# A change to a kernel

A Trainium2 kernel in raw Bass. Each change is traced through the code before it is run; then its result is given, and at the end why.

## The inputs

From the reference program:

~~~python
kernel_name = 'mk_perceiver_d2_seqx_r8_84b3c4'
~~~

The reference program's inputs, by name, type and shape:

~~~text
x: float32 [1, 64, 128]
ctx_768: float32 [1, 6272, 96]
mask_BxS_bf1: bool [1, 64]
mask_BxS2_bf1: bool [1, 6272]
L0_xattn_Wq: float32 [128, 128]
L0_xattn_Wk: float32 [96, 128]
L0_xattn_Wv: float32 [96, 128]
L0_xattn_W_film_in: float32 [128, 256]
L0_xattn_b_film_in: float32 [256]
L0_xattn_W_film_out: float32 [128, 256]
L0_xattn_b_film_out: float32 [256]
L0_xattn_g_norm_in: float32 [128]
L0_xattn_b_norm_in: float32 [128]
L0_xattn_g_norm_out: float32 [128]
L0_xattn_b_norm_out: float32 [128]
L0_xattn_g_ffn: float32 [128]
L0_xattn_b_ffn: float32 [128]
L0_xattn_W1: float32 [128, 512]
L0_xattn_b1: float32 [512]
L0_xattn_W2: float32 [512, 128]
L0_xattn_b2: float32 [128]
L0_xattn_log_dt: float32 [128]
L0_xattn_A_re: float32 [128, 64]
L0_xattn_A_im: float32 [128, 64]
L0_xattn_C_re: float32 [128, 64]
L0_xattn_C_im: float32 [128, 64]
L0_xattn_D_skip: float32 [128]
L0_xattn_mod_gate: float32 []
L0_attn_gate_w1: float32 [128, 32]
L0_attn_gate_b1: float32 [32]
L0_attn_gate_w2: float32 [32, 32]
L0_attn_gate_b2: float32 [32]
L0_attn_U_w: float32 [128, 32]
L0_attn_V_w: float32 [128, 32]
L0_attn_conv_w: float32 [128, 3]
L0_attn_out_w: float32 [32, 128]
L0_attn_out_b: float32 [128]
L0_ffn_gate_w: float32 [8, 128]
L0_ffn_gate_b: float32 [8]
L0_ffn_w1: float32 [8, 128, 512]
L0_ffn_b1: float32 [8, 512]
L0_ffn_w2: float32 [8, 512, 128]
L0_ffn_b2: float32 [8, 128]
L0_ffn_sw1: float32 [128, 512]
L0_ffn_sb1: float32 [512]
L0_ffn_sw2: float32 [512, 128]
L0_ffn_sb2: float32 [128]
L1_xattn_Wq: float32 [128, 128]
L1_xattn_bq: float32 [128]
L1_xattn_Wk: float32 [96, 128]
L1_xattn_bk: float32 [128]
L1_xattn_Wv: float32 [96, 128]
L1_xattn_bv: float32 [128]
L1_xattn_Wo: float32 [128, 128]
L1_xattn_bo: float32 [128]
L1_xattn_scale: float32 [1]
L1_attn_q_proj_weight: float32 [128, 128]
L1_attn_k_proj_weight: float32 [128, 128]
L1_attn_v_proj_weight: float32 [128, 128]
L1_attn_o_proj_weight: float32 [128, 128]
L1_ffn_Wr: float32 [128, 8]
L1_ffn_norm_w: float32 [8, 128]
L1_ffn_Wg: float32 [8, 128, 256]
L1_ffn_Wu: float32 [8, 128, 256]
L1_ffn_Wd: float32 [8, 256, 128]
L1_ffn_f_norm: float32 [128]
L1_ffn_fWg: float32 [128, 64]
L1_ffn_fWu: float32 [128, 64]
L1_ffn_fWd: float32 [64, 128]
~~~

## The kernel

This version passes the check below. Parts that the changes do not touch are left out, as marked.

~~~python
from contextlib import ExitStack
import concourse.bass as bass
import numpy as np
from concourse import mybir
F32 = mybir.dt.float32
BF16 = mybir.dt.bfloat16
U8 = mybir.dt.uint8
I32 = mybir.dt.int32
U32 = mybir.dt.uint32
ALU = mybir.AluOpType
ACT = mybir.ActivationFunctionType
AX_X = mybir.AxisListType.X
T, D, G, DC = 64, 128, 6272, 96
P = 128
NC = G // P
KA = DC + 2
H0, DH0 = 4, 32
H1, DH1 = 16, 8
TOPK = 32
NEG = -1e30
FREQ = T + 1
RA = RB = 8
# ... lines 23 to 27 left out
NQ = H1 // SQ
GROUPS = [list(range(g, min(g + 4, NC))) for g in range(0, NC, 4)]
RING = 4
SLICE = 7
NSL = NC // SLICE
BANK = 512
SB0 = [(s, min(BANK, G - s)) for s in range(0, G, BANK)]
TWO_PI = 6.2831850
# ... lines 36 to 41 stand in the diff
BLOB_S = {"a_re": (P, D), "a_im": (P, D), "c_re": (P, D), "c_im": (P, D), "log_dt": (P, D),
          "turn0": (P, 1), "mask_h1": (P, H1)}
BLOB_M = {"film_w": (D, 4 * D), "wvT0": (D, DC), "g_in": (T, D), "b_in": (T, D), "g_out": (T, D), "b_out": (T, D),
          "gate": (P, 1), "sel_t": (P, T), "dft_x": (T, 2 * FREQ),
          "idft": (FREQ, 3 * T), "g_ffn": (D, 1), "b_ffn": (D, 1), "w1": (D, 4 * D), "b1T": (P, 4),
          "w2": (P, 4 * D), "eye_tri": (T, 2 * T), "gw1": (D, 32), "gb1": (32, 1), "gw2": (32, 32), "gb2": (32, 1),
          "u_w": (D, 32), "v_w": (D, 32), "conv": (D, 3), "out_w": (32, D), "iota8": (T, 8)}
BLOB_L = {"rgT": (D, 8), "moe_b1T": (P, 36),
          "wq1": (D, D), "wkT1": (D, KA), "wv1": (KA, D), "bq1": (D, 1), "scale1": (P, 1), "wo1": (P, NQ * D),
          "mask_q": (P, SQ), "sel_r": (P, P), "wk1": (KA, D), "rep_q": (P, KS), "wqT2": (D, D), "wkT2": (D, D), "wvT2": (D, D), "woT2": (D, D),
          "causal": (T, T), "mask_p": (P, 2), "wr": (D, 8), "norm_wT": (D, 8)}
BLOBS = {"blob_a": BLOB_A, "blob_s": BLOB_S, "blob_m": BLOB_M, "blob_l": BLOB_L}
ROWS = {0: {"film_b": 4 * D, "film_1": 4 * D, "out_b": D}, 32: {"moe_b2": 9 * D},
        64: {"e_mask": KA, "b2": D, "d_skip": D, "rb": 8, "bo1": D}}
ROWS_WIDTH = max(sum(t.values()) for t in ROWS.values())
def width(table):
    return sum(c for _, c in table.values())
def offsets(table):
    at, out = 0, {}
    for name, (r, c) in table.items():
        out[name] = (r, at, c)
        at += c
    return out
# ... lines 65 to 77 stand in the diff
q1_ps q1_bd qq1_ps qq1_bf ctx_bf v1_ps v1_sb
max_ps max_used negm1 fix_ps qq_fixed s1_ps p_ready pv_done acc_used z_part zt_ps o_ready y1_ps
qk2_ps q2_sb k2_bd v2_ps v2_bd s2_ps d2_ready p2_ready pT_ps pT_sb o2_ps o2_ready y2_ps
r6_ready h6_sb rt6_ps l6_max l6_exp e6_up_ps e6_gelu e6_gu e6_y_ps out_ready
# ... lines 82 to 85 left out
def perceiver_kernel(nc, dram, out):
    with ExitStack() as ctx:
        def sb(name, shape, dt=F32):
            return ctx.enter_context(nc.sbuf_tensor(name, shape, dt))
        S = {n: ctx.enter_context(nc.semaphore(n)) for n in SEMAPHORES}
        stack_ld = [ctx.enter_context(nc.semaphore(f"stack_ld{i}")) for i in range(2)]
        ld_ctxT = [ctx.enter_context(nc.semaphore(f"ld_ctxT{i}")) for i in range(4)]
        blob = {n: sb(n, [P, width(t)]) for n, t in BLOBS.items()}
        W = {}
        for bn, table in BLOBS.items():
            for n, (r, at, c) in offsets(table).items():
                W[n] = blob[bn][0:r, at:at + c]
# ... lines 98 to 103 left out
        onec = sb("onec", [P, 4 * T])
        one_at = {n: onec[part:part + 1, :] for part, table in ROWS.items() for n in table}
        ctxT = sb("ctxT", [P, G])
        ctxn = sb("ctxn", [P, NC * DC])
        scores = sb("scores", [P, 2 * G])
        late = sb("late", [P, G])
# ... lines 110 to 116 stand in the diff
                 late[:, 0:G // 2].bitcast(BF16)]
        kstack = [t[0:KS, a:a + G // 2].bitcast(BF16) for t, a in ((ctxn, 0), (moe_w1, 0), (ctxT, 0), (ctxT, G // 2))]
        e_gu = scores[:, G:G + 8 * 4 * P]
        e_dn = scores[:, G + 8 * 4 * P:G + 8 * 4 * P + 8 * 2 * D]
        gmask = ctxn[DC:DC + 1, 0:G // 4].bitcast(U8)
        tmask = sb("tmask", [P, 1], U8)
        st = sb("st", [T, 6]); mv = sb("mv", [T, 2]); ve = sb("ve", [T, 1]); rstd = sb("rstd", [T, 1])
        mhalf = sb("mhalf", [P, 1])
        x0 = sb("x0", [T, D]); xin = sb("xin", [T, D]); x0T = sb("x0T", [P, T])
        qq0 = sb("qq0", [KA, H0 * T])
        top = sb("top", [P, 2, TOPK])
# ... lines 128 to 134 stand in the diff
        xt2 = sb("xt2", [T, D]); nt = sb("nt", [T, D])
        nt2 = sb("nt2", [T, D]); x1 = sb("x1", [T, D]); uT = sb("uT", [P, T + 2])
        cumT = sb("cumT", [P, T]); g1 = sb("g1", [32, T]); ub = sb("ub", [32, T]); us = sb("us", [32, T])
        ge2 = sb("ge2", [32, T]); ge3 = sb("ge3", [32, T]); ge4 = sb("ge4", [32, T]); gpre = sb("gpre", [32, T]); rpre = sb("rpre", [T, 8])
# ... lines 139 to 144 left out
        mx = sb("mx", [P, 8, len(SB0)]); nm = sb("nm", [P, 8, 2])
        x4 = sb("x4", [T, D]); n4T = sb("n4T", [P, 2, T])
        q2 = sb("q2", [P, T]); m2 = sb("m2", [T, H1]); s2 = sb("s2", [T, H1])
        i2 = sb("i2", [T, H1]); ooT = sb("ooT", [P, T])
# ... lines 149 to 152 left out
        def carve(region, parts, *shapes):
            at, tiles = 0, []
            for shape in shapes:
                n = int(np.prod(shape))
                t = region[0:parts, at:at + n]
                if len(shape) > 1:
                    names = "abc"[:len(shape)]
                    t = t.rearrange(f"p ({' '.join(names)}) -> p {' '.join(names)}",
                                    **{k: v for k, v in zip(names, shape)})
                tiles.append(t)
                at += n
            assert at <= region.shape[1], (at, region.shape)
# ... lines 165 to 172 stand in the diff
        pre0, hid0, pab = carve(mid, P, (4 * T,), (4 * T,), (4 * D,))
        pa = pab[0:FREQ, 0:2 * D].rearrange("p (c d) -> p c d", c=2)
        pb = pab[0:FREQ, 2 * D:4 * D].rearrange("p (c d) -> p c d", c=2)
        y1 = xm
        pre, = carve(mid, P, (2, BANK))
        hid, krest = carve(probs, P, (9 * 4 * T,), (2, BANK))
        qbd, om = carve(ctxn[:, G // 2:], P, (H1, T), (2, SQ * T))
        qq1b_all, qst_all = carve(moe_w1[:, G // 2:], P, (H1 * T // 2,), (H1 * T // 2,))
        qrest, = carve(mid, P, (H1 * T,))
        qq1b, qst = qq1b_all[0:KA, :].bitcast(BF16), qst_all[0:KS, :].bitcast(BF16)
        o1, z1, zi, o2 = carve(mid, P, (NQ, T), (NQ, T), (NQ, T), (NQ, T))
# ... lines 184 to 195 stand in the diff
        @block.sync
# ... lines 197 to 210 stand in the diff
            sp.wait_ge(S["mask_row"], 4)
# ... lines 212 to 218 stand in the diff
            sp.dma_start(moe_w2, dram["moe_w2"]).then_inc(S["ld_w2"], 16)
            for m in range(H1 // 2):
                j = m // 2
                if m == 0:
                    sp.wait_ge(S["moe_y_ps"], 9)
                    sp.wait_ge(S["k_low"], len(SB0))
                elif m == 2:
                    sp.wait_ge(S["v1_ps"], len(SB0))
                    sp.wait_ge(S["ctx_bf"], 4)
                elif m % 2 == 0:
                    sp.wait_ge(S["s1_ps"], len(GROUPS) * (j - 1))
                slot = kstack[m % 4]
                if m < 4:
                    sp.dma_start(slot[48:64, :], dram["fill"][0:16, :].bitcast(BF16)).then_inc(stack_ld[j % 2], 16)
                    sp.dma_start(slot[SHIFT_ROW:SHIFT_ROW + 1, :], dram["fill"][16:17, :].bitcast(BF16)).then_inc(stack_ld[j % 2], 16)
                for row, kp, _ in STACK:
                    sp.dma_start(slot[row:row + PAIR, :], kpart[kp][PAIR * m:PAIR * (m + 1), :]).then_inc(stack_ld[j % 2], 16)
            sp.wait_ge(stack_ld[0], stack_count(2))
            sp.wait_ge(stack_ld[1], stack_count(3))
            sp.dma_start(e_gu, dram["e_gu"]).then_inc(S["ld_gu"], 16)
            sp.dma_start(e_dn, dram["e_dn"]).then_inc(S["ld_down"], 16)
            sp.wait_ge(S["out_ready"], 1)
            sp.dma_start(out, acc[:, 3, :]).then_inc(S["out_stored"], 16)
            sp.wait_ge(S["out_stored"], 16)
        @block.gpsimd
        def _(pool):
            chain = [0]
            def link(ins):
                chain[0] += 1
                ins.then_inc(S["pool_chain"], 1)
                pool.wait_ge(S["pool_chain"], chain[0])
            def rsqrt(n):
                pool.wait_ge(S["var_ready"], n)
# ... lines 252 to 271 stand in the diff
            tt(sar[:, :], sdt[:, :], W["a_re"], ALU.mult).then_inc(S["s4_theta"], 1)
            link(tt(sth[:, :], sdt[:, :], W["a_im"], ALU.mult))
            link(nc.gpsimd.tensor_scalar(stt_[:, :], sth[:, :], 1.0 / (2.0 * np.pi), 0.0, ALU.mult, ALU.add))
            for l in range(8):
                nc.gpsimd.tensor_scalar(turns[:, l, :], stt_[:, :], float(RB * l), 0.25, ALU.mult, ALU.add)
# ... lines 277 to 282 stand in the diff
            pool.wait_ge(S["s4_z"], 1)
            link(tt(g4[:, 4, :], smore[:, 0, :], smore[:, 1, :], ALU.mult))
            link(tt(g4[:, 5, :], smore[:, 0, :], smore[:, 2, :], ALU.mult))
            link(nc.gpsimd.tensor_scalar(g4[:, 6, :], g4[:, 4, :], 1.0, -1.0, ALU.mult, ALU.add))
            link(tt(g4[:, 7, :], g4[:, 6, :], W["a_re"], ALU.mult))
            link(tt(g4[:, 8, :], g4[:, 5, :], W["a_im"], ALU.mult))
            link(tt(g4[:, 9, :], g4[:, 7, :], g4[:, 8, :], ALU.add))
            link(tt(g4[:, 7, :], g4[:, 5, :], W["a_re"], ALU.mult))
            link(tt(g4[:, 8, :], g4[:, 6, :], W["a_im"], ALU.mult))
            link(tt(g4[:, 10, :], g4[:, 7, :], g4[:, 8, :], ALU.subtract))
            pool.wait_ge(S["s4_gain"], 1)
            link(tt(g4[:, 9, :], g4[:, 9, :], g4[:, 3, :], ALU.mult))
            link(tt(g4[:, 10, :], g4[:, 10, :], g4[:, 3, :], ALU.mult))
            link(tt(g4[:, 11, :], W["c_re"], g4[:, 9, :], ALU.mult))
            link(tt(g4[:, 12, :], W["c_im"], g4[:, 10, :], ALU.mult))
            link(tt(g4[:, 13, :], g4[:, 11, :], g4[:, 12, :], ALU.subtract))
            link(tt(g4[:, 11, :], W["c_re"], g4[:, 10, :], ALU.mult))
            link(tt(g4[:, 12, :], W["c_im"], g4[:, 9, :], ALU.mult))
            link(tt(g4[:, 14, :], g4[:, 11, :], g4[:, 12, :], ALU.add))
            nc.gpsimd.tensor_scalar(g4[0:64, 0, :], g4[0:64, 13, :], 2.0, 0.0, ALU.mult, ALU.add)
            nc.gpsimd.tensor_scalar(g4[64:128, 0, :], g4[64:128, 14, :], -2.0, 0.0, ALU.mult, ALU.add)
            nc.gpsimd.tensor_scalar(g4[0:64, 1, :], g4[0:64, 14, :], -2.0, 0.0, ALU.mult, ALU.add)
            link(nc.gpsimd.tensor_scalar(g4[64:128, 1, :], g4[64:128, 13, :], -2.0, 0.0, ALU.mult, ALU.add))
            pool.wait_ge(S["s4_sin"], 1)
            pool.wait_ge(S["s4_mag"], 1)
            al = g4[:, 0:1, :].to_broadcast([P, 8, D])
            be = g4[:, 1:2, :].to_broadcast([P, 8, D])
# ... lines 310 to 312 left out
            tt(s4p[:, :, :].rearrange("p d l -> p l d"), kint[:, 16:24, :], mags[:, 0:8, :], ALU.mult).then_inc(S["s4_pq"], 1)
            tt(s4q[:, :, :].rearrange("p d l -> p l d"), turns[:, 16:24, :], mags[:, 8:16, :], ALU.mult).then_inc(S["s4_pq"], 1)
            pool.wait_ge(S["ld_m"], 16)
# ... lines 316 to 321 stand in the diff
                a, b = ctx_cuts[i], ctx_cuts[i + 1]
                pool.wait_ge(ld_ctxT[i], 16)
                nc.gpsimd.tensor_scalar(ctx_bf[:, a:b], ctxT[0:KA, a:b], 1.0, 0.0, ALU.mult, ALU.add).then_inc(S["ctx_bf"], 1)
            def key_low(n):
                s, w = SB0[n]
                pool.wait_ge(S["k_mid"], n + 1)
                tt(kpart[2][:, s:s + w], krest[:, n % 2, 0:w], kpart[1][:, s:s + w], ALU.subtract).then_inc(S["k_low"], 1)
            done = 0
            for norm, keys in K_LOW:
                for n in range(done, keys):
                    key_low(n)
                if norm:
                    rsqrt(norm)
                done = keys
            for n in range(7, 11):
                rsqrt(n)
        @block.scalar
        def _(act):
            chain = [0]
            def link(ins):
                chain[0] += 1
                ins.then_inc(S["act_chain"], 1)
                act.wait_ge(S["act_chain"], chain[0])
# ... lines 345 to 350 stand in the diff
                last = A_(mags[:, 8 + l, :], sar[:, :], ACT.Exp, scale=float(l))
            link(A_(smore[:, 0, :], sar[:, :], ACT.Exp))
            last.then_inc(S["s4_mag"], 1)
            def evac_scores(n):
# ... lines 355 to 366 stand in the diff
                A_(ztop[:, k, :], top[:, k, :], ACT.Exp, bias=negm0[:, k:k + 1], accum_out=z0[:, k:k + 1])\
# ... lines 368 to 378 stand in the diff
                    if s >= 2:
                        act.wait_ge(S["slice_used"], s - 1)
                    slot = (s % 2) * 2 + k
# ... lines 382 to 391 stand in the diff
                s, w = SB0[n]
                act.wait_ge(S["k_ps"], n + 1)
                A_(kpart[0][:, s:s + w], A[:, n % 4, 0:w], ACT.Copy).then_inc(S["k_hi"], 1)
            def key_mid(n):
                s, w = SB0[n]
                act.wait_ge(S["k_rest"], n + 1)
                A_(kpart[1][:, s:s + w], krest[:, n % 2, 0:w], ACT.Copy).then_inc(S["k_mid"], 1)
# ... lines 399 to 406 left out
            A_(hid0[:, :], pre0[:, :], ACT.Gelu).then_inc(S["gelu0_ready"], 1)
# ... lines 408 to 410 left out
            A_(ge2[:, :], gpre[:, :], ACT.Exp, scale=-1.0).then_inc(S["g2_exp"], 1)
            keys_at("gla")
            act.wait_ge(S["route_pre"], 1)
            A_(rex[:, :], rpre[:, :], ACT.Exp, scale=-1.0).then_inc(S["route_exp"], 1)
            keys_at("moe")
            key_mid(len(SB0) - 1)
            for p in range(5):
                act.wait_ge(S["moe_pre"], p + 1)
                w = BANK if p < 4 else 256
                A_(hid[:, p * BANK:p * BANK + w], pre[:, p % 2, 0:w], ACT.Gelu).then_inc(S["moe_gelu"], 1)
            for b in range(V_GAP):
                act.wait_ge(S["v1_ps"], b + 1)
                A_(v1[:, 4 * b * D:(4 * b + 4) * D], B[b % 2][:, :], ACT.Copy).then_inc(S["v1_sb"], 1)
            act.wait_ge(S["qst_ps"], 1)
            A_(qst[:, :], A[0:KS, 2:4, :].rearrange("p a b -> p (a b)"), ACT.Copy).then_inc(S["qst_hi"], 1)
            act.wait_ge(S["qst_rest"], 1)
            A_(qst[64:KS, :], qrest[64:KS, :], ACT.Copy).then_inc(S["qst_mid"], 1)
            for b in range(V_GAP, 13):
                act.wait_ge(S["v1_ps"], b + 1)
                n = min(4, NC - 4 * b)
                A_(v1[:, 4 * b * D:(4 * b + n) * D], B[b % 2][:, 0:n * D], ACT.Copy).then_inc(S["v1_sb"], 1)
# ... lines 432 to 443 left out
            A_(p2[:, :, :], d2[:, :, :], ACT.Exp).then_inc(S["p2_ready"], 1)
            act.wait_ge(S["l6_max"], 1)
            A_(ex6[:, :], B[3][0:T, 0:8], ACT.Exp, bias=nm6[:, :], accum_out=z6[:, :]).then_inc(S["l6_exp"], 1)
            for p in range(4):
                act.wait_ge(S["e6_up_ps"], p + 1)
                src = A[:, p, :].rearrange("p (e u f t) -> p e u f t", e=2, u=2, f=2)[:, :, 0, :, :]
                A_(gl6[:, 2 * p:2 * p + 2, :, :], src, ACT.Gelu).then_inc(S["e6_gelu"], 1)
        @block.vector
        def _(dve):
# ... lines 453 to 455 left out
            def link(ins):
                chain[0] += 1
                ins.then_inc(S["vec_chain"], 1)
                dve.wait_ge(S["vec_chain"], chain[0])
            def layernorm(dst, src, signal=None, meanwhile=None):
                link(V.bn_stats(st[:, :], src))
                link(V.bn_aggr(mv[:, :], st[:, :]))
                V.tensor_scalar_add(ve[:, :], mv[:, 1:2], EPS_LN).then_inc(S["var_ready"], 1)
# ... lines 464 to 466 left out
                dve.wait_ge(S["rstd_ready"], norm[0])
# ... lines 468 to 481 left out
            V.tensor_tensor(q0bd[:, :].rearrange("p (h t) -> p h t", h=H0),
                            B[0][:, T:2 * T].unsqueeze(1).to_broadcast([P, H0, T]),
                            W["mask_h0"].unsqueeze(2).to_broadcast([P, H0, T]), ALU.mult).then_inc(S["q0_bd"], 1)
            dve.wait_ge(S["qq0_ps"], 1)
            V.tensor_copy(qq0[:, :], B[1][0:KA, 0:H0 * T]).then_inc(S["qq0_sb"], 1)
            layernorm(xin[:, :], x0[:, :])
            def chunk_max(n):
                k, (s, w) = n // len(SB0), SB0[n % len(SB0)]
                dve.wait_ge(S["scores_evac"], n + 1)
                for i in range(w // P):
                    c = s // P + i
                    last = V.max(cand[:, k, 8 * c:8 * c + 8], scores[:, k * G + c * P:k * G + (c + 1) * P])
                last.then_inc(S["scores_max"], 1)
            def top32(k):
                dve.wait_ge(S["scores_max"], len(SB0) * (k + 1))
                for r in range(TOPK // 8):
                    src = cand if r == 0 else cwork
                    link(V.max(top[:, k, 8 * r:8 * r + 8], src[:, k, :]))
                    if r < TOPK // 8 - 1:
                        link(V.match_replace(cwork[:, k, :], top[:, k, 8 * r:8 * r + 8], src[:, k, :], -3e38))
                tau = top[:, k, TOPK - 1:TOPK]
                V.tensor_scalar(negm0[:, k:k + 1], top[:, k, 0:1], -1.0, None, ALU.mult).then_inc(S["cand_ready"], 1)
                link(V.tensor_scalar(ge[:, :], cand[:, k, :], tau, None, ALU.is_ge))
                link(V.tensor_reduce(cnt[:, 2 * k:2 * k + 1], ge[:, :], AX_X, ALU.add))
                link(V.tensor_reduce(cnt[:, 2 * k + 1:2 * k + 2],
                                     ge[:, :].rearrange("p (c e) -> p c e", e=8)[:, :, 7], AX_X, ALU.add))
# ... lines 508 to 514 stand in the diff
                    link(V.tensor_scalar(g4[:, 14, :], stt_[:, :], 1.0, 0.25, ALU.mult, ALU.add))
                    link(V.tensor_scalar(g4[:, 13, :], g4[:, 14, :], ROUND, ROUND, ALU.add, ALU.subtract))
                    link(V.tensor_scalar(g4[:, 12, :], stt_[:, :], ROUND, ROUND, ALU.add, ALU.subtract))
                    link(V.tensor_tensor(smore[:, 3, :], g4[:, 14, :], g4[:, 13, :], ALU.subtract))
                    V.tensor_tensor(smore[:, 4, :], stt_[:, :], g4[:, 12, :], ALU.subtract).then_inc(S["s4_cs"], 1)
                    dve.wait_ge(S["s4_inv"], 1)
                    V.reciprocal(g4[:, 3, :], g4[:, 2, :]).then_inc(S["s4_gain"], 1)
            top32(0)
# ... lines 523 to 538 stand in the diff
            need_exact = dve.value_load(flag[0:1, 0:1], min_val=0, max_val=1)
            with dve.If(need_exact > 0):
                step = [0]
                def slow(ins):
# ... lines 543 to 548 stand in the diff
                        src = tile if r == 0 else late[:, :]
                        slow(V.max(top[:, k, 8 * r:8 * r + 8], src))
                        slow(V.match_replace(late[:, :], top[:, k, 8 * r:8 * r + 8], src, -3e38))
                    slow(V.tensor_scalar(late[:, :], late[:, :], -2e38, -1e36, ALU.is_gt, ALU.mult))
                    slow(V.tensor_tensor(tile, tile, late[:, :], ALU.add))
            V.tensor_scalar(negm0[:, :], top[:, :, 0], -1.0, None, ALU.mult).then_inc(S["topk_final"], 1)
            dve.wait_ge(S["topk_final"], 1)
            V.tensor_scalar(rz0[:, :], top[:, :, 0], -1.0, None, ALU.mult).then_inc(S["negm0"], 2)
            dve.wait_ge(S["ld_tmask"], 16)
# ... lines 558 to 574 stand in the diff
                    dve.wait_ge(S["ld_rows"], 16 * len(ROWS))
                    V.scalar_tensor_tensor(W["film_1"], W["film_b"], W["gate"][0:1, :], W["film_1"],
                                           ALU.mult, ALU.add).then_inc(S["film_row"], 1)
                    link(V.tensor_tensor(xin[:, :], xin[:, :], W["g_in"], ALU.mult))
                    link(V.tensor_tensor(xin[:, :], xin[:, :], W["b_in"], ALU.add))
            def key_rest(place):
                for n in range(*K_AT[place]):
                    s, w = SB0[n]
                    dve.wait_ge(S["k_hi"], n + 1)
                    if n >= 2:
# ... lines 585 to 592 stand in the diff
            link(V.tensor_tensor(sh[:, :], x0[:, :], B[1][0:T, 3 * D:4 * D], ALU.add))
            key_rest("film")
            dve.wait_ge(S["xf_ps"], 1)
            xf = B[2][0:FREQ, 0:2 * D].rearrange("p (c d) -> p c d", c=2)
            dve.wait_ge(S["kf_sb"], 1)
            V.tensor_tensor(pa[:, :, :], xf, kf[:, 0:1, :].to_broadcast([FREQ, 2, D]), ALU.mult)
            V.tensor_tensor(pb[:, :, :], xf, kf[:, 1:2, :].to_broadcast([FREQ, 2, D]), ALU.mult).then_inc(S["prod_ready"], 1)
            key_rest("xf")
            dve.wait_ge(S["y_ps"], 1)
# ... lines 602 to 608 left out
            dve.wait_ge(S["up0_ps"], 1)
            V.tensor_tensor(pre0[:, :].rearrange("p (c t) -> p c t", c=4), B[3][:, 0:4 * T].rearrange("p (c t) -> p c t", c=4),
                            W["b1T"].unsqueeze(2).to_broadcast([P, 4, T]), ALU.add).then_inc(S["pre0_ready"], 1)
# ... lines 612 to 688 left out
            V.tensor_tensor(qbd[:, :, :], q1[:, :].unsqueeze(1).to_broadcast([P, H1, T]),
                            W["mask_h1"].unsqueeze(2).to_broadcast([P, H1, T]), ALU.mult).then_inc(S["q1_bd"], 1)
            dve.wait_ge(S["qq1_ps"], 2)
            V.tensor_copy(qq1b[:, :], A[0:KA, 0:2, :].rearrange("p a b -> p (a b)")).then_inc(S["qq1_bf"], 1)
# ... lines 693 to 700 left out
            def shift_quad(j):
                dve.wait_ge(S["max_used"], 2 * len(SB0) * (j + 1))
# ... lines 703 to 716 left out
            for j in range(NQ):
# ... lines 718 to 721 left out
                dve.wait_ge(S["pv_done"], len(GROUPS) * (j + 1))
                for i in range(2):
                    V.tensor_tensor(om[:, i, :].rearrange("p (h t) -> p h t", h=SQ),
                                    B[i][:, 0:SQ * T].rearrange("p (h t) -> p h t", h=SQ),
                                    W["mask_q"].unsqueeze(2).to_broadcast([P, SQ, T]), ALU.mult).then_inc(S["acc_used"], 1)
# ... lines 727 to 741 left out
            V.tensor_tensor(kbd[:, :, :], B[3][:, T:2 * T].unsqueeze(1).to_broadcast([P, H1, T]),
                            W["mask_h1"].unsqueeze(2).to_broadcast([P, H1, T]), ALU.mult).then_inc(S["k2_bd"], 1)
            dve.wait_ge(S["v2_ps"], 1)
            V.tensor_tensor(vbd[:, :, :, :], B[0][:, 0:D].rearrange("p (q h c) -> p q h c", h=2, c=8),
                            W["mask_p"].unsqueeze(1).unsqueeze(3).to_broadcast([P, 8, 2, 8]), ALU.mult).then_inc(S["v2_bd"], 1)
# ... lines 747 to 755 left out
            V.tensor_copy(pT[:, :, :], A[:, 2, :].rearrange("p (q t) -> p q t", q=8)).then_inc(S["pT_sb"], 1)
            dve.wait_ge(S["o2_ps"], 1)
            V.tensor_tensor(oo[:, :].rearrange("p (h c) -> p h c", c=8), B[1][0:T, 0:D].rearrange("p (h c) -> p h c", c=8),
                            i2[:, :].unsqueeze(2).to_broadcast([T, H1, 8]), ALU.mult).then_inc(S["o2_ready"], 1)
# ... lines 760 to 767 left out
            V.scalar_tensor_tensor(ve[:, :], msq[:, 0:1], EPS_RMS, mv[:, 1:2], ALU.add, ALU.add).then_inc(S["var_ready"], 1)
            V.tensor_scalar_add(nt[:, :], u6[:, :], 0.0).then_inc(S["norm_ready"], 1)
            norm[0] += 1
            dve.wait_ge(S["rstd_ready"], norm[0])
# ... lines 772 to 776 left out
            V.tensor_tensor(h6e[:, :, :], h6T[:, :].unsqueeze(1).to_broadcast([P, 8, T]),
                            W["norm_wT"].unsqueeze(2).to_broadcast([P, 8, T]), ALU.mult).then_inc(S["h6_sb"], 1)
# ... lines 779 to 809 left out
        def _(pe):
            mm = nc.tensor.matmul
            idT = W["ident"][0:T, 0:T]
            def one(out_, lhsT, rhs, start=True, stop=True):
                return mm(out_, lhsT, rhs, start=start, stop=stop)
# ... lines 815 to 821 left out
            one(B[1][0:KA, 0:H0 * T], W["wkT0"], q0bd[:, :], stop=False)
            one(B[1][0:KA, 0:H0 * T], W["e_mask"], one_at["e_mask"], start=False).then_inc(S["qq0_ps"], 1)
            pe.wait_ge(S["qq0_sb"], 1)
            for n in range(2 * len(SB0)):
# ... lines 826 to 832 stand in the diff
                one(A[:, n % 4, 0:w], qq0[:, k * P:(k + 1) * P], ctxT[0:KA, s:s + w]).then_inc(S["scores_ps"], 1)
# ... lines 834 to 890 stand in the diff
                    if n >= 4:
                        pe.wait_ge(S["k_rest"], n - 3)
                    one(A[:, n % 4, 0:w], W["wk1"], ctxT[0:KA, s:s + w]).then_inc(S["k_ps"], 1)
            pe.wait_ge(S["kf_sb"], 1)
            pe.wait_ge(S["film_row"], 1)
            pe.wait_ge(S["flag_ps"], 1)
            pe.wait_ge(S["topk_final"], 1)
            one(B[1][0:T, :], one_at["film_b"][:, 0:T], W["film_1"], stop=False)
            pe.wait_ge(S["cT_sb"], 1)
            pe.wait_ge(S["wcf_sb"], 1)
            one(B[1][0:T, :], cT[:, :], wcf[:, :], start=False).then_inc(S["film_ps"], 1)
            pe.wait_ge(S["ld_l"], 16)
            project_keys("film")
            pe.wait_ge(S["xm_ready"], 1)
            for c in range(2):
                last = one(B[2][0:FREQ, c * D:(c + 1) * D], W["dft_x"][:, c * FREQ:(c + 1) * FREQ], xm2[:, :])
            last.then_inc(S["xf_ps"], 1)
            project_keys("xf")
            pe.wait_ge(S["prod_ready"], 1)
# ... lines 910 to 913 left out
            one(yo, W["idft"][:, 2 * T:], pa[:, 1, :], start=False).then_inc(S["y_ps"], 1)
# ... lines 915 to 920 left out
            last.then_inc(S["up0_ps"], 1)
# ... lines 922 to 951 left out
            one(B[3][0:T, 0:8], one_at["rb"][:, 0:T], W["rb"], start=False).then_inc(S["route_ps"], 1)
# ... lines 953 to 969 left out
            pe.wait_ge(S["k_rest"], len(SB0))
# ... lines 971 to 993 left out
            for i in range(2):
                one(A[0:KA, i, :], W["wkT1"], qbd[:, 8 * i:8 * i + 8, :].rearrange("p h t -> p (h t)")).then_inc(S["qq1_ps"], 1)
# ... lines 996 to 1132 left out
    for row, _, _ in STACK:
# ... lines 1134 to 1141 left out
def lay_out(i):
# ... lines 1143 to 1147 left out
    x0, a0, m0, x1, a1, m1 = ({k[len(s):]: v for k, v in i.items() if k.startswith(s)} for s in
# ... lines 1149 to 1171 left out
    w["wk1"] = np.concatenate([x1["Wk"], np.zeros((1, D), np.float32), x1["bk"][None]], 0)
    w["wv1"] = np.concatenate([x1["Wv"], np.zeros((1, D), np.float32), x1["bv"][None]], 0)
    w["scale1"] = over(x1["scale"], P).reshape(P, 1)
    w["wo1"] = np.concatenate([np.tile(x1["Wo"][32 * j:32 * j + 32], (4, 1)) for j in range(NQ)], 1)
# ... lines 1176 to 1178 left out
    w["wr"], w["norm_wT"] = m1["Wr"], m1["norm_w"].T
    out = {}
    for bn, table in BLOBS.items():
        a = np.zeros((P, width(table)), np.float32)
# ... lines 1183 to 1185 left out
    out["rows"] = np.zeros((3, ROWS_WIDTH), np.float32)
    for part, table in ROWS.items():
        at = 0
        for n, k in table.items():
            out["rows"][part // 32, at:at + k] = w[n]
            at += k
# ... lines 1192 to 1198 stand in the diff
    out["moe_w1"] = np.concatenate([m0["w1"].transpose(1, 0, 2).reshape(D, -1), m0["sw1"]], 1)
    out["moe_w2"] = np.concatenate([m0["w2"].reshape(32, P, D), m0["sw2"].reshape(4, P, D)], 0).transpose(1, 0, 2).reshape(P, -1)
    out["e_gu"] = np.concatenate([m1["Wg"], m1["Wu"]], 2).transpose(1, 0, 2).reshape(D, -1)
    out["e_dn"] = m1["Wd"].reshape(16, P, D).transpose(1, 0, 2).reshape(P, -1)
    return {k: np.ascontiguousarray(a) for k, a in out.items()}
def kernel(**inputs):
# ... lines 1205 to 1208 left out
    dram = {n: nc.dram_tensor(f"in_{n}", a.shape, mybir.dt.from_np(a.dtype), kind="ExternalInput").ap()
            for n, a in arrays.items()}
    out = nc.dram_tensor("out", (T, D), F32, kind="ExternalOutput").ap()
    perceiver_kernel(nc, dram, out)
    r = _run(nc, [{f"in_{n}": a for n, a in arrays.items()}], core_ids=[0])
    return r.results[0]["out"].reshape(1, T, D)
~~~

## The check

Each version is built for the chip and then run in the instruction-level simulator with its race detector on. The run must end, and the outputs must be finite and agree with the reference within bounds. A version can fail by a data race, a semaphore race, a deadlock, NaN or inf, wrong values, a read of memory that it has not written, or a refusal by the build. The simulator fills memory that was never written with NaN and refuses most reads of bytes that still belong to an earlier tile. The race detector takes semaphore waits and drains, with what follows from them, as order. Queue order serves between TensorE's matmuls and transposes, except in the row-tile case below; on another engine it does not order a compute instruction's write after an earlier compute instruction's read, whatever the distance. It also counts as data races, when nothing orders them, two engines on one PSUM bank and 32-partition quadrant, reads included; two matmuls from different row tiles of one tiling mode into one bank and quadrant; and two Pool instructions in which different Q7 cores both read or both write the same 16 partitions, the cores being counted from each operand's start partition. A wait on an engine's compute instruction covers its earlier compute instructions. Most reads of SBUF or PSUM bytes last written under another tensor's name are refused, padding included.

## Change 1, to the kernel above

~~~diff
--- before.py
+++ after.py
@@ -36,6 +36,8 @@
 ROUND = 1.5 * 2.0 ** 23
 K_AT = {"film": (0, 1), "xf": (1, 2), "y": (2, 4), "up": (4, 5), "mlp": (5, 8), "gla": (8, 10), "moe": (10, 13)}
 K_LOW = [(3, 2), (4, 4), (5, 4), (6, 9), (None, 13)]
+KF_AT = 4
+SIN_AT, TURNS_AT = 13, 7
 V_GAP = 5
 EPS_LN, EPS_RMS = 1e-5, 1e-6
 BLOB_A = {"x": (T, D), "ident": (P, P), "wq0": (D, D), "wkT0": (D, KA), "mask_h0": (P, H0)}
@@ -65,13 +67,13 @@
 SEMAPHORES = """
 tokT_ps tokT_sb norm_ready k_ps k_hi k_rest k_mid k_low qst_ps qst_hi qst_rest qst_mid qst_sb
 ld_a ld_s ld_m ld_l ld_rows ld_gmask ld_tmask ld_ctx ld_dft ld_w1 ld_w2 ld_gu ld_down out_stored
-var_ready rstd_ready ctx_aug mask_row
+var_ready rstd_ready mask_row
 q0_ps q0_bd qq0_ps qq0_sb
 scores_ps scores_evac scores_max cand_ready negm0 z0_ready sel0_ready
 rep_ready flag_ps topk_final e_ready w_ready slice_used attnT_ps attnT_sb
 dt_ready s4_theta s4_turns s4_sin s4_mag s4_pq m1_ps m1_sb kf_ps kf_sb
 s4_z s4_cs s4_inv s4_gain
-wcf_ps wcf_sb film_row cT_ps cT_sb film_ps xm_ready xf_ps prod_ready y_ps up0_ps
+wcf_ps wcf_sb film_row c2T_ps c2T_sb c2_ps c2_sb cT_ps cT_sb film_ps xm_ready xf_ps prod_ready y_ps up0_ps
 pre0_ready gelu0_ready mlp0_ps
 ut_ps ut_sb g1_ps g1_sb g2_ps g2_pre g2_exp glob_ready diag_ready blk1_ps
 route_ps route_pre route_exp moe_up_ps moe_pre moe_gelu moe_y_ps moe_acc
@@ -110,7 +112,6 @@
         probs = sb("probs", [P, RING * 1024])
         moe_w1 = sb("moe_w1", [P, 9 * 4 * D])
         moe_w2 = ctxn[:, 0:9 * 4 * D]
-        attnT = late[:, 0:NC * T]
         ctx_bf = late[0:KA, NC * T:NC * T + G // 2].bitcast(BF16)
         v1 = scores[:, 0:NC * D]
         kpart = [scores[:, G:G + G // 2].bitcast(BF16), scores[:, G + G // 2:2 * G].bitcast(BF16),
@@ -128,7 +129,8 @@
         cnt = sb("cnt", [P, 4]); bad = sb("bad", [P, 2]); flag = sb("flag", [1, 2], I32)
         flagf = sb("flagf", [1, 4])
         negm0 = sb("negm0", [P, 2]); ztop = sb("ztop", [P, 2, TOPK]); z0 = sb("z0", [P, 2]); rz0 = sb("rz0", [P, 2])
-        tmf = sb("tmf", [P, 1]); seln = sb("seln", [P, 2, T])
+        tmf = sb("tmf", [P, 1]); seln = sb("seln", [P, T]); rho = sb("rho", [P, 1])
+        c2T = sb("c2T", [DC, P]); c2 = sb("c2", [P, DC])
         cT = sb("cT", [DC, T]); wcf = probs[0:DC, RING * 1024 - 4 * D:RING * 1024];
         xm = sb("xm", [T, D]); xm2 = sb("xm2", [T, D]); kf = sb("kf", [FREQ, 2, D])
         sh = sb("sh", [T, D]); xt = sb("xt", [T, D]); hn = sb("hn", [T, D]); hT = sb("hT", [P, T])
@@ -165,8 +167,9 @@
             return tiles
         mid = sb("mid", [P, 2 * 2 * NC * 8])
         cand, cwork = carve(mid, P, (2, NC * 8), (2, NC * 8))
-        m1, dft_k = carve(late, P, (8, D), (RB * 2 * FREQ,))
-        s4p, s4q, g4, ge = carve(moe_w1, P, (D, RA), (D, RB), (16, D), (NC * 8,))
+        s4p, s4q, g4, _, ge = carve(moe_w1, P, (D, RA), (D, RB), (16, D), (16,), (NC * 8,))
+        m1, dft_k = carve(moe_w1[:, D * (RA + RB):], P, (8, D), (RB * 2 * FREQ,))
+        attnT, = carve(mid, P, (3, BANK))
         turns, kint = carve(late, P, (24, D), (24, D))
         mags, smore = carve(probs, P, (16, D), (5, D))
         sdt, sar, sth, stt_, q0bd = carve(scores[:, 2 * G - 6 * D:2 * G], P, (D,), (D,), (D,), (D,), (H0 * T,))
@@ -184,12 +187,13 @@
         kbd, d2_all, p2_all, pT = carve(probs, P, (H1, T), (H1, T), (H1, T), (8, T))
         d2, p2 = d2_all[0:T], p2_all[0:T]
         vbd, = carve(mid[:, 4 * NQ * T:], P, (8, 2, 8))
-        h6e, gl6, gu6 = carve(attnT, P, (8, T), (8, 2, T), (8, 2, T))
+        h6e, gl6, gu6 = carve(late, P, (8, T), (8, 2, T), (8, 2, T))
         u1 = v = n3 = n4 = hn
         h6, oo = nt2, nt2
         A = ctx.enter_context(nc.psum_tensor("A", [P, 4, BANK], F32))
         B = [ctx.enter_context(nc.psum_tensor(f"B{i}", [P, BANK], F32)) for i in range(4)]
         block = ctx.enter_context(nc.Block())
+        attn_bank = [B[2], B[3], A[:, 0, :], A[:, 1, :]]
         def chunk_cols(t, c):
             return t[:, c * P:(c + 1) * P]
         ctx_cuts = [0, 3 * BANK, 6 * BANK, 9 * BANK, G]
@@ -197,14 +201,13 @@
         def _(sp):
             sp.dma_start(blob["blob_a"][:, :], dram["blob_a"]).then_inc(S["ld_a"], 16)
             sp.dma_start(gmask, dram["gmask"]).then_inc(S["ld_gmask"], 16)
+            sp.dma_start(blob["blob_s"][:, :], dram["blob_s"]).then_inc(S["ld_s"], 16)
             for part, table in ROWS.items():
                 n = sum(table.values())
                 sp.dma_start(rows[part:part + 1, 0:n], dram["rows"][part // 32:part // 32 + 1, 0:n]).then_inc(S["ld_rows"], 16)
             for i in range(4):
                 a, b = ctx_cuts[i], ctx_cuts[i + 1]
-                sp.dma_start(ctxT[0:DC, a:b], dram["ctxT"][:, a:b]).then_inc(ld_ctxT[i], 16)
-                if i == 0:
-                    sp.dma_start(blob["blob_s"][:, :], dram["blob_s"]).then_inc(S["ld_s"], 16)
+                sp.dma_start(ctxT[0:KA, a:b], dram["ctxT"][:, a:b]).then_inc(ld_ctxT[i], 16)
             sp.dma_start(tmask[:, :], dram["tmask"]).then_inc(S["ld_tmask"], 16)
             sp.dma_start(blob["blob_m"][:, :], dram["blob_m"]).then_inc(S["ld_m"], 16)
             sp.dma_start(blob["blob_l"][:, :], dram["blob_l"]).then_inc(S["ld_l"], 16)
@@ -212,7 +215,7 @@
             sp.dma_start(ctxn[:, :], dram["ctxn"]).then_inc(S["ld_ctx"], 16)
             sp.wait_ge(S["s4_pq"], 2)
             sp.dma_start(dft_k, dram["dft_k"]).then_inc(S["ld_dft"], 16)
-            sp.wait_ge(S["m1_ps"], 1)
+            sp.wait_ge(S["kf_ps"], 1)
             sp.wait_ge(S["rep_ready"], 1)
             sp.dma_start(moe_w1[:, :], dram["moe_w1"]).then_inc(S["ld_w1"], 16)
             sp.wait_ge(S["cT_ps"], 1)
@@ -252,20 +255,7 @@
                 nc.gpsimd.tensor_tensor(rstd[:, :], ve[:, :], mhalf[0:T, :], ALU.pow).then_inc(S["rstd_ready"], 1)
                 pool.wait_ge(S["rstd_ready"], n)
             link(nc.gpsimd.memset(mhalf[:, :], -0.5))
-            for i in range(4):
-                a, b = ctx_cuts[i], ctx_cuts[i + 1]
-                nc.gpsimd.memset(ctxT[DC:KA, a:b], 1.0).then_inc(S["ctx_aug"], 1)
-            pool.wait_ge(S["ctx_aug"], 4)
             rsqrt(1)
-            pool.wait_ge(S["ld_gmask"], 16)
-            for i in range(4):
-                a, b = ctx_cuts[i], ctx_cuts[i + 1]
-                pool.wait_ge(S["ctx_aug"], i + 1)
-                nc.gpsimd.tensor_scalar(ctxT[DC:DC + 1, a:b], gmask[:, a:b], -1.0, -NEG, ALU.add, ALU.mult)\
-                    .then_inc(S["mask_row"], 1)
-                pool.wait_ge(S["mask_row"], i + 1)
-                if i == 0:
-                    rsqrt(2)
             tt = nc.gpsimd.tensor_tensor
             pool.wait_ge(S["dt_ready"], 1)
             pool.wait_ge(S["ld_s"], 16)
@@ -277,6 +267,7 @@
                 nc.gpsimd.tensor_scalar(turns[:, 8 + l, :], stt_[:, :], float(RB * l), 0.0, ALU.mult, ALU.add)
                 last = nc.gpsimd.tensor_scalar(turns[:, 16 + l, :], stt_[:, :], float(l), W["turn0"], ALU.mult, ALU.add)
             last.then_inc(S["s4_turns"], 1)
+            rsqrt(2)
             link(tt(g4[:, 0, :], W["a_re"], W["a_re"], ALU.mult))
             link(tt(g4[:, 1, :], W["a_im"], W["a_im"], ALU.mult))
             tt(g4[:, 2, :], g4[:, 0, :], g4[:, 1, :], ALU.add).then_inc(S["s4_inv"], 1)
@@ -316,6 +307,7 @@
             for j in range(3):
                 nc.gpsimd.tensor_scalar(diag[:, j, :], W["ident"], W["conv"][:, j:j + 1], 0.0, ALU.mult, ALU.add)\
                     .then_inc(S["diag_ready"], 1)
+            pool.wait_ge(S["s4_pq"], 2)
             pool.wait_ge(S["topk_final"], 1)
             pool.wait_ge(S["mask_row"], 4)
             for i in range(4):
@@ -345,6 +337,11 @@
             A_ = nc.scalar.activation
             act.wait_ge(S["ld_s"], 16)
             A_(sdt[:, :], W["log_dt"], ACT.Exp).then_inc(S["dt_ready"], 1)
+            act.wait_ge(S["ld_gmask"], 16)
+            for i in range(4):
+                a, b = ctx_cuts[i], ctx_cuts[i + 1]
+                act.wait_ge(ld_ctxT[i], 16)
+                A_(ctxT[DC:DC + 1, a:b], gmask[:, a:b], ACT.Copy, scale=-NEG, bias=NEG).then_inc(S["mask_row"], 1)
             act.wait_ge(S["s4_theta"], 1)
             for l in range(8):
                 A_(mags[:, l, :], sar[:, :], ACT.Exp, scale=float(RB * l))
@@ -355,12 +352,12 @@
                 k, (s, w) = n // len(SB0), SB0[n % len(SB0)]
                 act.wait_ge(S["scores_ps"], n + 1)
                 A_(scores[:, k * G + s:k * G + s + w], A[:, n % 4, 0:w], ACT.Copy).then_inc(S["scores_evac"], 1)
-            for n in range(4):
+            for n in range(SIN_AT):
                 evac_scores(n)
             act.wait_ge(S["s4_cs"], 1)
             A_(turns[:, :, :], kint[:, :, :], ACT.Sin, scale=TWO_PI).then_inc(S["s4_sin"], 1)
             A_(smore[:, 1:3, :], smore[:, 3:5, :], ACT.Sin, scale=TWO_PI).then_inc(S["s4_z"], 1)
-            for n in range(4, 2 * len(SB0)):
+            for n in range(SIN_AT, 2 * len(SB0)):
                 evac_scores(n)
             for k in range(2):
                 act.wait_ge(S["negm0"], k + 1)
@@ -368,11 +365,10 @@
                     .then_inc(S["z0_ready"], 1)
             act.wait_ge(S["s4_pq"], 2)
             act.wait_ge(S["topk_final"], 1)
-            banks = [list(range(b, min(b + 8, NC))) for b in range(0, NC, 8)]
             def evac_attn(b):
                 act.wait_ge(S["attnT_ps"], b + 1)
-                a, n = banks[b][0], len(banks[b])
-                A_(attnT[:, a * T:(a + n) * T], B[2 + b % 2][:, 0:n * T], ACT.Copy).then_inc(S["attnT_sb"], 1)
+                n = len(GROUPS[b]) * P
+                A_(attnT[:, b % 3, 0:n], attn_bank[b % 4][:, 0:n], ACT.Copy).then_inc(S["attnT_sb"], 1)
             done = 0
             for s in range(NSL):
                 for k in range(2):
@@ -382,10 +378,10 @@
                     A_(probs[:, slot * 896:(slot + 1) * 896],
                        scores[:, k * G + s * 896:k * G + (s + 1) * 896], ACT.Exp, bias=negm0[:, k:k + 1])\
                         .then_inc(S["e_ready"], 1)
-                while s >= 1 and done < len(banks) and banks[done][-1] < SLICE * (s - 1):
+                while s >= 1 and GROUPS[done][-1] < SLICE * (s - 1):
                     evac_attn(done)
                     done += 1
-            while done < len(banks):
+            while done < len(GROUPS):
                 evac_attn(done)
                 done += 1
             def key_hi(n):
@@ -508,7 +504,7 @@
                 link(V.tensor_tensor(bad[:, k:k + 1], cnt[:, 2 * k:2 * k + 1], cnt[:, 2 * k + 1:2 * k + 2], ALU.add))
             for n in range(len(SB0)):
                 chunk_max(n)
-                if n == 1:
+                if n == TURNS_AT - 1:
                     dve.wait_ge(S["s4_turns"], 1)
                     link(V.tensor_scalar(kint, turns, ROUND, ROUND, ALU.add, ALU.subtract))
                     link(V.tensor_tensor(kint, turns, kint, ALU.subtract))
@@ -523,16 +519,8 @@
             for n in range(len(SB0), 2 * len(SB0)):
                 chunk_max(n)
             top32(1)
-            dve.wait_ge(S["m1_ps"], 1)
-            for q in range(2):
-                V.tensor_tensor(m1[:, 4 * q:4 * q + 4, :].rearrange("p g (d b) -> p (g d) b", b=RB),
-                                A[:, q, :].rearrange("p (g d b) -> p (g d) b", g=4, b=RB),
-                                W["mask_h1"].unsqueeze(1).unsqueeze(3).to_broadcast([P, 4, H1, RB])
-                                .rearrange("p g d b -> p g d b"), ALU.mult).then_inc(S["m1_sb"], 1)
             dve.wait_ge(S["scores_evac"], 2 * len(SB0))
             V.tensor_scalar_add(rz0[:, :], bad[:, :], 0.0).then_inc(S["rep_ready"], 1)
-            dve.wait_ge(S["kf_ps"], 1)
-            V.tensor_copy(kf[:, :, :], A[0:FREQ, 3, 0:2 * D].rearrange("p (c d) -> p c d", c=2)).then_inc(S["kf_sb"], 1)
             dve.wait_ge(S["flag_ps"], 1)
             link(V.tensor_reduce(flagf[:, 0:1], B[1][0:1, 0:2], AX_X, ALU.add))
             link(V.tensor_scalar(flag[:, 0:1], flagf[:, 0:1], float(2 * P * TOPK), None, ALU.is_gt))
@@ -543,6 +531,7 @@
                     step[0] += 1
                     ins.then_inc(S["vec_slow"], 1)
                     dve.wait_ge(S["vec_slow"], step[0])
+                dve.wait_ge(S["s4_pq"], 2)
                 for k in range(2):
                     tile = scores[:, k * G:(k + 1) * G]
                     for r in range(TOPK // 8):
@@ -558,17 +547,29 @@
             link(V.tensor_copy(tmf[:, :], tmask[:, :]))
             dve.wait_ge(S["z0_ready"], 2)
             link(V.reciprocal(rz0[:, :], z0[:, :]))
+            link(V.tensor_tensor(rho[:, :], z0[:, 1:2], rz0[:, 0:1], ALU.mult))
             link(V.tensor_scalar(rz0[:, :], rz0[:, :], tmf[:, :], 1.0 / H0, ALU.mult, ALU.mult))
             dve.wait_ge(S["ld_m"], 16)
-            for k in range(2):
-                V.tensor_scalar(seln[:, k, :], W["sel_t"], rz0[:, k:k + 1], None, ALU.mult).then_inc(S["sel0_ready"], 1)
+            V.tensor_scalar(seln[:, :], W["sel_t"], rz0[:, 1:2], None, ALU.mult).then_inc(S["sel0_ready"], 1)
             for s in range(NSL):
+                e = [probs[:, ((s % 2) * 2 + k) * 896:((s % 2) * 2 + k + 1) * 896] for k in range(2)]
                 for k in range(2):
                     dve.wait_ge(S["e_ready"], 2 * s + k + 1)
-                    slot = (s % 2) * 2 + k
-                    e = probs[:, slot * 896:(slot + 1) * 896]
-                    V.scalar_tensor_tensor(e, scores[:, k * G + s * 896:k * G + (s + 1) * 896],
-                                           top[:, k, TOPK - 1:TOPK], e, ALU.is_ge, ALU.mult).then_inc(S["w_ready"], 1)
+                    last = V.scalar_tensor_tensor(e[k], scores[:, k * G + s * 896:k * G + (s + 1) * 896],
+                                                  top[:, k, TOPK - 1:TOPK], e[k], ALU.is_ge, ALU.mult)
+                link(last)
+                V.scalar_tensor_tensor(e[0], e[0], rho[:, :], e[1], ALU.mult, ALU.add).then_inc(S["w_ready"], 1)
+                if s == 0:
+                    dve.wait_ge(S["m1_ps"], 1)
+                    for q in range(2):
+                        V.tensor_tensor(m1[:, 4 * q:4 * q + 4, :].rearrange("p g (d b) -> p (g d) b", b=RB),
+                                        A[:, q, :].rearrange("p (g d b) -> p (g d) b", g=4, b=RB),
+                                        W["mask_h1"].unsqueeze(1).unsqueeze(3).to_broadcast([P, 4, H1, RB])
+                                        .rearrange("p g d b -> p g d b"), ALU.mult).then_inc(S["m1_sb"], 1)
+                if s == KF_AT:
+                    dve.wait_ge(S["kf_ps"], 1)
+                    V.tensor_copy(kf[:, :, :], A[0:FREQ, 3, 0:2 * D].rearrange("p (c d) -> p c d", c=2))\
+                        .then_inc(S["kf_sb"], 1)
                 if s == 2:
                     dve.wait_ge(S["wcf_ps"], 1)
                     V.tensor_scalar(wcf[:, :], A[0:DC, 2, :], W["gate"][0:DC, :], None, ALU.mult).then_inc(S["wcf_sb"], 1)
@@ -585,8 +586,12 @@
                         dve.wait_ge(S["k_low"], n - 1)
                     V.tensor_tensor(krest[:, n % 2, 0:w], A[:, n % 4, 0:w], kpart[0][:, s:s + w], ALU.subtract)\
                         .then_inc(S["k_rest"], 1)
+            dve.wait_ge(S["c2T_ps"], 1)
+            V.tensor_copy(c2T[:, :], B[0][0:DC, 0:P]).then_inc(S["c2T_sb"], 1)
+            dve.wait_ge(S["c2_ps"], 1)
+            V.tensor_copy(c2[:, :], B[1][:, 0:DC]).then_inc(S["c2_sb"], 1)
             dve.wait_ge(S["cT_ps"], 1)
-            V.tensor_copy(cT[:, :], B[0][0:DC, 0:T]).then_inc(S["cT_sb"], 1)
+            V.tensor_copy(cT[:, :], B[0][0:DC, P:P + T]).then_inc(S["cT_sb"], 1)
             dve.wait_ge(S["film_ps"], 1)
             link(V.tensor_tensor(xm[:, :], xin[:, :], B[1][0:T, 0:D], ALU.mult))
             V.tensor_tensor(xm2[:, :], xm[:, :], B[1][0:T, D:2 * D], ALU.add).then_inc(S["xm_ready"], 1)
@@ -826,7 +831,6 @@
                 k, (s, w) = n // len(SB0), SB0[n % len(SB0)]
                 if k == 0 and s in ctx_cuts:
                     pe.wait_ge(ld_ctxT[ctx_cuts.index(s)], 16)
-                    pe.wait_ge(S["ctx_aug"], ctx_cuts.index(s) + 1)
                     pe.wait_ge(S["mask_row"], ctx_cuts.index(s) + 1)
                 if n >= 4:
                     pe.wait_ge(S["scores_evac"], n - 3)
@@ -834,57 +838,64 @@
             pe.wait_ge(S["ld_m"], 16)
             pe.wait_ge(S["scores_evac"], 2 * len(SB0))
             one(A[0:DC, 2, :], W["wvT0"], W["film_w"]).then_inc(S["wcf_ps"], 1)
+            pe.wait_ge(S["rep_ready"], 1)
+            one(B[1][0:1, 0:2], onec[:, 0:1], bad[:, :]).then_inc(S["flag_ps"], 1)
             pe.wait_ge(S["s4_pq"], 2)
             for g in range(8):
                 last = one(A[:, g // 4, (g % 4) * P:(g % 4 + 1) * P],
                            s4p[:, 16 * g:16 * g + 16, :].rearrange("p d l -> p (d l)"),
                            s4q[:, 16 * g:16 * g + 16, :].rearrange("p d l -> p (d l)"))
             last.then_inc(S["m1_ps"], 1)
-            pe.wait_ge(S["ld_dft"], 16)
-            pe.wait_ge(S["m1_sb"], 2)
-            for ri_ in range(2):
-                o = A[0:FREQ, 3, ri_ * D:(ri_ + 1) * D]
-                for bb in range(RB):
-                    last = one(o, dft_k[:, (bb * 2 + ri_) * FREQ:(bb * 2 + ri_ + 1) * FREQ],
-                               m1[:, :, :].rearrange("p g (d b) -> p b (g d)", b=RB)[:, bb, :],
-                               start=(bb == 0), stop=(bb == RB - 1 and ri_ == 1))
-                if ri_ == 0:
-                    last = one(o, one_at["d_skip"][:, 0:FREQ], W["d_skip"], start=False)
-            last.then_inc(S["kf_ps"], 1)
-            pe.wait_ge(S["rep_ready"], 1)
-            one(B[1][0:1, 0:2], onec[:, 0:1], bad[:, :]).then_inc(S["flag_ps"], 1)
-            pe.wait_ge(S["sel0_ready"], 2)
+            def spectrum():
+                pe.wait_ge(S["ld_dft"], 16)
+                pe.wait_ge(S["m1_sb"], 2)
+                for ri_ in range(2):
+                    o = A[0:FREQ, 3, ri_ * D:(ri_ + 1) * D]
+                    for bb in range(RB):
+                        last = one(o, dft_k[:, (bb * 2 + ri_) * FREQ:(bb * 2 + ri_ + 1) * FREQ],
+                                   m1[:, :, :].rearrange("p g (d b) -> p b (g d)", b=RB)[:, bb, :],
+                                   start=(bb == 0), stop=(bb == RB - 1 and ri_ == 1))
+                    if ri_ == 0:
+                        last = one(o, one_at["d_skip"][:, 0:FREQ], W["d_skip"], start=False)
+                last.then_inc(S["kf_ps"], 1)
             pe.wait_ge(S["ld_ctx"], 16)
-            banks = [list(range(b, min(b + 8, NC))) for b in range(0, NC, 8)]
             def values(b):
                 pe.wait_ge(S["attnT_sb"], b + 1)
-                for c in banks[b]:
-                    last = one(B[0][0:DC, 0:T], ctxn[:, c * DC:(c + 1) * DC], attnT[:, c * T:(c + 1) * T],
+                for i, c in enumerate(GROUPS[b]):
+                    last = one(B[0][0:DC, 0:P], ctxn[:, c * DC:(c + 1) * DC], attnT[:, b % 3, i * P:(i + 1) * P],
                                start=(c == 0), stop=(c == NC - 1))
-                if b == len(banks) - 1:
-                    last.then_inc(S["cT_ps"], 1)
-            for c in range(NC):
-                s, i = divmod(c, SLICE)
-                if i == 0:
-                    pe.wait_ge(S["w_ready"], 2 * s + 2)
-                b = c // 8
-                if c % 8 == 0 and b >= 2:
-                    pe.wait_ge(S["attnT_sb"], b - 1)
-                for k in range(2):
-                    slot = (s % 2) * 2 + k
-                    last = one(B[2 + b % 2][:, (c % 8) * T:(c % 8 + 1) * T],
-                               probs[:, slot * 896 + i * P:slot * 896 + (i + 1) * P], seln[:, k, :],
-                               start=(k == 0), stop=(k == 1))
-                if c in (banks[b][-1],) and i == SLICE - 1:
-                    last.then_inc(S["attnT_ps"], 1)
-                    pe.nop().then_inc(S["slice_used"], 1)
-                elif c == banks[b][-1]:
-                    last.then_inc(S["attnT_ps"], 1)
-                elif i == SLICE - 1:
-                    last.then_inc(S["slice_used"], 1)
-                if c == banks[b][-1] and b >= 1:
-                    values(b - 1)
-            values(len(banks) - 1)
+                return last
+            for b, cs in enumerate(GROUPS):
+                if b == 2:
+                    pe.wait_ge(S["m1_sb"], 2)
+                if b >= 4:
+                    pe.wait_ge(S["attnT_sb"], b - 3)
+                for i, c in enumerate(cs):
+                    s = c // SLICE
+                    if c % SLICE == 0:
+                        pe.wait_ge(S["w_ready"], s + 1)
+                    last = nc.tensor.transpose(attn_bank[b % 4][:, i * P:(i + 1) * P],
+                                               probs[:, (s % 2) * 2 * 896 + (c % SLICE) * P:(s % 2) * 2 * 896 + (c % SLICE + 1) * P],
+                                               W["ident"])
+                    if c == cs[-1]:
+                        last.then_inc(S["attnT_ps"], 1)
+                    elif c % SLICE == SLICE - 1:
+                        last.then_inc(S["slice_used"], 1)
+                if b >= 2:
+                    last = values(b - 2)
+                    if cs[-1] % SLICE == SLICE - 1:
+                        last.then_inc(S["slice_used"], 1)
+                if b == 3:
+                    spectrum()
+            values(len(GROUPS) - 2)
+            values(len(GROUPS) - 1).then_inc(S["c2T_ps"], 1)
+            pe.wait_ge(S["flag_ps"], 1)
+            pe.wait_ge(S["topk_final"], 1)
+            pe.wait_ge(S["c2T_sb"], 1)
+            nc.tensor.transpose(B[1][:, 0:DC], c2T[:, :], W["ident"][0:DC, 0:DC]).then_inc(S["c2_ps"], 1)
+            pe.wait_ge(S["c2_sb"], 1)
+            pe.wait_ge(S["sel0_ready"], 1)
+            one(B[0][0:DC, P:P + T], c2[:, :], seln[:, :]).then_inc(S["cT_ps"], 1)
             def project_keys(place):
                 for n in range(*K_AT[place]):
                     s, w = SB0[n]
@@ -1192,7 +1203,7 @@
     out["dft_k"] = w["dft_k"]
     out["fill"] = np.concatenate([np.zeros((16, G // 2), np.uint32), np.full((1, G // 2), 0x3F803F80, np.uint32)], 0).view(np.float32)
     c = i["ctx_768"][0]
-    out["ctxT"] = c.T
+    out["ctxT"] = np.concatenate([c.T, np.zeros((1, G), np.float32), np.ones((1, G), np.float32)], 0)
     out["ctxn"] = c.reshape(NC, P, DC).transpose(1, 0, 2).reshape(P, -1)
     out["gmask"] = i["mask_BxS2_bf1"].view(np.uint8).reshape(1, G)
     out["tmask"] = dup(i["mask_BxS_bf1"].view(np.uint8).reshape(T, 1))
~~~

### Trace

1. The hunks in order.
- Constants: adds `KF_AT = 4`, `SIN_AT, TURNS_AT = 13, 7`.
- Semaphores: drops `ctx_aug`, adds `c2T_ps c2T_sb c2_ps c2_sb`.
- Buffers: `attnT` leaves `late` for `mid`, `seln` shrinks, and `rho`, `c2T`, `c2` are new. `m1`/`dft_k` go to `moe_w1`, `ge` shifts by 16, `h6e` takes `late`, and `attn_bank` is B2, B3, A0, A1.
- sync: `ld_s` is earlier, ctxT loads have 98 rows, and the `moe_w1` load waits on `kf_ps`.
- Pool: memsets and mask rows go, `rsqrt(2)` moves, an `s4_pq` wait is added.
- ACT: writes the mask rows, Sin moves to after 13 evacuations, `evac_attn` works by GROUPS.
- DVE: turns work after n=6, the m1 and kf reads go inside the slice loop, e0 and e1 are merged, `c2T` and `c2` are copied.
- PE: transposes replace the selection matmuls, `values` lags by two, `spectrum()` follows b=3, and a c2 tail is added.
- Host: `ctxT` gains a zeros row and a ones row.

2. Mask row. ACT writes `ctxT[DC:DC + 1, a:b]` from `gmask` after `ld_gmask` and `ld_ctxT[i]`, so the DMA of 98 rows lands first. Both start on partition 96. With Copy, 1e30·m − 1e30 gives 0 or −1e30, as before. Row 97 is ones from the host. PE waits `ld_ctxT` and `mask_row` i+1. The ctxn DMA, which overwrites `gmask`, waits `mask_row` 4. The removed `ctx_aug` guarded only the memsets.

3. `rsqrt(2)` now follows `s4_turns`. Could this lock? Pool needs `dt_ready` (ACT's first instruction) and `ld_s`; neither depends on layernorm 2. DVE reaches `var_ready` 2 through `qq0_ps`, which needs no `rstd` 2. Then Pool goes on to `s4_inv`, which DVE wants only after n=6. No cycle.

4. Sin placement. DVE at n=6 needs seven evacuations, and ACT performs 13 before `s4_cs`. The scratch `scores[:, 2G-768:]` starts at column 5504 of the k=1 tile, first overwritten by evacuation n=23. At that point ACT has passed `s4_cs`, which follows DVE's reads of `stt_` and, through `s4_turns`, Pool's. Closed.

5. `moe_w1` layout. s4p is 0..1024, s4q 1024..2048, g4 2048..4096, gap to 4112, ge 4112..4504, under 4608. `m1` is 2048..3072 and `dft_k` has 8·2·65 = 1040 columns, 3072..4112, ending exactly at ge. The dft DMA waits `s4_pq` 2, after Pool's last use of g4; DVE's uses of rows 12–14 reach Pool by `s4_cs`, `s4_z`. DVE writes `m1` after `m1_ps`, itself after `s4_pq`. The full `moe_w1` load waits `kf_ps` (last PE read of m1, dft_k, and earlier s4p, s4q) and `rep_ready` (after DVE's ge reads).

6. `late`. Turns and kint fill 6144 columns. New writers without the old `m1_ps` order are the slow path and ctx_bf; each has `wait_ge(S["s4_pq"], 2)`. The probs slots over `mags` are guarded by ACT's own `s4_pq` wait.

7. `attnT` in `mid`: 1536 of 1568 columns, over cand and cwork. ACT waits `topk_final`, which follows DVE's last reads there. Later `pab` is written after `xf_ps`, beyond all `values`.

8. Merge on DVE. `link(last)` waits on the k=1 product, which covers k=0; then `e[0]*rho + e[1]`. `rho = z1/z0` is linked before rz0 is scaled in place.

9. PE and ACT loops by hand. b=0 (c 0–3) and b=1 (4–7) need `w_ready` 1 and 2; c=6 gives `slice_used` 1. At s=2 ACT exps, then evacuates group 0 since 3 < 7. b=2 waits `m1_sb` 2, writes A0, then values(0) needs `attnT_sb` 1: given. b=3: c=13 gives `slice_used` 2, c=14 needs `w_ready` 3, available. values(1) needs `attnT_sb` 2: ACT at s=3 evacuates ends 7 and 11 < 14. Then `spectrum()`.

10. Middle: b=5 gives `slice_used` 3 at c=20; ACT s=4 evacuates groups 3 and 4, needing `attnT_ps` 5, already issued. values(3) proceeds. b=6 ends at 27, also a slice end: values(4) needs `attnT_sb` 5, then increments `slice_used` to 4. ACT s=5 evacuates 5 and 6. DVE waits `kf_ps` only after `w_ready` 5, and spectrum was at b=3.

11. Last: c=34 and c=41 give 5 and 6; ACT s=6 evacuates group 7, enough for b=9, and the rest drain. Group 12 has one chunk, n=128; values(10), (11), (12) follow. No deadlock.

12. Reuse. Bank b%4 waits `attnT_sb` b−3, i.e. group b−4 evacuated. Slot b%3 was read by values(b−3), issued at iteration b−1; ACT's `attnT_ps` b+1 is later on PE, and the Trainium skill (TensorE page) has matmuls completing in program order. Exp slots: e[1]'s read precedes `w_ready`, then PE, then `slice_used`.

13. Banks. m1 reads of A0/A1 precede b=2. wcf sits in A2 and kf in A3, neither in `attn_bank`. B0 carries c2T alone, with its one start at c=0; the PSUM page's warning that a second start clears the bank's bits matters only at cT, after c2T was copied. B1: the transpose waits `flag_ps` and `topk_final`, so DVE's flag read is over; `c2_sb` precedes the film matmul. Project_keys into A0/A1 follows `attnT_sb` 13.

14. Shapes: c2T [96,128] against identity [96,96] gives [128,96]; `c2` with `seln` gives [96,64]. Legal fp32 outputs.

15. Space: c2T 512 + c2 384 + rho 4 − seln 256 is about 644 bytes per partition. Several allocations are in lines left out, so the total cannot be formed. Semaphores grow by three.

16. Weighing: no fault found. The riskiest new access is ACT's write of `attnT[:, b % 3]` over a slot PE read, closed by `act.wait_ge(S["attnT_ps"], b + 1)` standing after values(b−3). Residual risk is the unseen space total and hidden users of changed names. The forecast is a pass.

Verdict before the run: it passes the check (chance of passing: 82 in 100).

### Result

The version passed the check.

## Why change 1 passed

A near version failed with a data race:

~~~text
RaceCondition: Single-core race (core 0)
WRITE(probs) without proper synchronization with prior op READ(probs) which is PE instruction #91, but this WRITE is only synchronized with PE instructions through #90.
Prior Instruction I-1798 :  PE Matmult wait:S[w_ready]>=4 out=[dt.float32@B3_set+128:[[512, 128], [1, 128]]] in=[dt.float32@blob_a_set+128:[[486, 128], [1, 128]], dt.float32@probs_set+1792:[[4096, 128], [1, 128]]] start_tensor_calc=True stop_tensor_calc=True is_transpose=True tile_size=(128, 128) tile_position=(0, 0) 
[cut]
~~~

From that version to this one:

~~~diff
--- before.py
+++ after.py
@@ -865,6 +865,5 @@
                     last = one(B[0][0:DC, 0:P], ctxn[:, c * DC:(c + 1) * DC], attnT[:, b % 3, i * P:(i + 1) * P],
                                start=(c == 0), stop=(c == NC - 1))
-                if b == len(GROUPS) - 1:
-                    last.then_inc(S["c2T_ps"], 1)
+                return last
             for b, cs in enumerate(GROUPS):
                 if b == 2:
@@ -881,12 +880,14 @@
                     if c == cs[-1]:
                         last.then_inc(S["attnT_ps"], 1)
-                    if c % SLICE == SLICE - 1:
-                        (pe.nop() if c == cs[-1] else last).then_inc(S["slice_used"], 1)
+                    elif c % SLICE == SLICE - 1:
+                        last.then_inc(S["slice_used"], 1)
                 if b >= 2:
-                    values(b - 2)
+                    last = values(b - 2)
+                    if cs[-1] % SLICE == SLICE - 1:
+                        last.then_inc(S["slice_used"], 1)
                 if b == 3:
                     spectrum()
             values(len(GROUPS) - 2)
-            values(len(GROUPS) - 1)
+            values(len(GROUPS) - 1).then_inc(S["c2T_ps"], 1)
             pe.wait_ge(S["flag_ps"], 1)
             pe.wait_ge(S["topk_final"], 1)
~~~

The easiest place to break is a chunk that ends both a group and a slice. With groups of four and `SLICE = 7` these are c=27 and c=48. There the transpose's increment goes to `attnT_ps`, so the near version signalled with `(pe.nop() if c == cs[-1] else last).then_inc(S["slice_used"], 1)`.

The message's prior read is I-1798: `w_ready` >= 4, output at B3+128, `probs` at +1792. That matches c=21, the first chunk of slice 3 (group 5, i=1). The write is likely ACT's Exp for s=5, k=0, which waits for `slice_used` 4, the nop's increment at c=27. The message says that wait orders it only through PE #90, one short of this read; #90 is likely the transpose of c=20, which gave `slice_used` 3.

The rule is on the PSUM skill page: a nop's increment can fire once earlier instructions are dispatched, while an engine-attached one fires on completion. The message agrees.

The passing version takes `last = values(b - 2)` and, under `if cs[-1] % SLICE == SLICE - 1:`, increments on that real matmul. For b=6 it is the last matmul of `values(4)`, issued after all slice 3 transposes, and PE matmuls complete in program order. At c=48 no wait needs the seventh count.

On a chip. No chip run of this version is shown, and a pass in the simulator leaves that open.

The trace in hindsight. The forecast was right. Step 10 reached the deciding place: "b=6 ends at 27, also a slice end: values(4) needs `attnT_sb` 5, then increments `slice_used` to 4", and step 12 closed the reuse of the Exp slots.

Recounted: 1536 of 1568 columns, `dft_k` ending at 4112, evacuation n=23, 644 bytes and the evacuation schedule all hold.

Step 15 left the space total open, and step 16 unseen uses of changed names; the pass settles both for the build and the simulator only.

To carry over. When a change regroups PE work so that one instruction ends two units, check that each buffer-release increment sits on the last reading PE instruction, on a later real one or on a drain after it, not on a `nop` with neither a drain nor a covering wait before it.
